# A change to a kernel

A Trainium2 kernel in raw Bass. Each change is traced through the code before it is run; then its result is given, and at the end why.

## The inputs

From the reference program:

~~~python
kernel_name = 'mk_decoder_postln_d1_seqx_r8_c645d6'
~~~

The reference program's inputs, by name, type and shape:

~~~text
x: float32 [32, 64, 256]
ctx_512: float32 [32, 64, 64]
L0_attn_w_q: float32 [256, 256]
L0_attn_w_k: float32 [256, 256]
L0_attn_w_v: float32 [256, 256]
L0_attn_w_o: float32 [256, 256]
L0_ffn_gate_w: float32 [8, 256]
L0_ffn_w1: float32 [8, 128, 256]
L0_ffn_w2: float32 [8, 256, 128]
L0_ffn_w3: float32 [8, 128, 256]
L0_ffn_ws1: float32 [128, 256]
L0_ffn_ws2: float32 [256, 128]
L0_ffn_ws3: float32 [128, 256]
~~~

## The kernel

This version passes the check below. Parts that the changes do not touch are left out, as marked.

~~~python
from contextlib import ExitStack
import concourse.bass as bass
import numpy as np
from concourse import mybir
F32 = mybir.dt.float32
F32R = mybir.dt.float32r
F16 = mybir.dt.float16
BF16 = mybir.dt.bfloat16
ALU = mybir.AluOpType
ACT = mybir.ActivationFunctionType
AX = mybir.AxisListType
RMAX = bass.bass_isa.ReduceOp.max
RADD = bass.bass_isa.ReduceOp.add
P = 128
SEQ = 64
HID = 256
KC = HID // P
NE = 8
NB = 5
SH = 16
SD = HID // SH
SP_ = SH // 2
XP = 16
XD = 8
EPS = 1e-5
QB = 127.0
MAGIC = 12582912.0
TINY = 1e-30
C_IDENT = 0
# ... lines 30 to 39 stand in the diff
    c[:, C_IDENT:C_IDENT + P] = np.eye(P)
    col = np.arange(P)
    for pair in range(SP_):
        for part in range(2):
            c[part * SH + 2 * pair + col // SEQ, C_SELA + pair * P + col] = -1.0
    for pair in range(XP):
# ... lines 46 to 52 stand in the diff
    c[:, C_SIN:C_SIN + SD] = np.concatenate([-np.sin(angle), np.sin(angle)], 1)
    for h in range(2):
        c[:, C_MASKA + h] = (col % 32) // SD == h
    c[:, C_RANK:C_END] = (NE - np.arange(NE)) / (2.0 * NE)
# ... lines 57 to 60 left out
        self.later = not isinstance(base, int) or base > 0
def decoder_layer(nc, x, x_perm, ctx_in, wq, wk, wv, wo, gate, w1, w2, w3, ws1, ws2, ws3, const, out):
    ntiles = x.shape[0]
    with ExitStack() as stack:
        def sb(name, shape, dt=F32):
            return stack.enter_context(nc.sbuf_tensor(name, shape, dt))
# ... lines 67 to 71 left out
        def sig(name, per=1):
            handle = sem(name)
            rises[name] = per
            return handle
        def at(t, handle, n):
            per = rises[handle.name]
            return t.base * per + (t.shift * per + n)
        cst = sb("cst", [P, C_END])
        ident = cst[:, C_IDENT:C_IDENT + P]
        ident16 = sb("ident16", [P, P], F16)
# ... lines 82 to 88 stand in the diff
        wabs = sb("wabs", [P, 4])
        wsum = sb("wsum", [P, 4])
        wscale = sb("wscale", [P, 4])
# ... lines 92 to 97 left out
        score_c = sb("score_c", [P, 1])
        v_c = sb("v_c", [P, 1])
# ... lines 100 to 102 left out
        w13h = sb("w13h", [P, KC, COLS], F32R)
        w13l = sb("w13l", [P, KC, COLS], F32R)
        w2f = sb("w2f", [P, NE + 1, HID])
# ... lines 106 to 115 stand in the diff
        rope_c = sb("rope_c", [P, 2 * HID])
        rope_s = sb("rope_s", [P, 2 * HID])
        rope = sb("rope", [P, 2 * HID])
        qk_parts = sb("qk_parts", [P, 2 * SP_, 4, 32], F16)
        gvd = sb("gvd", [P, 2])
        vA = sb("vA", [P, 2, SP_, 2, SD + 1])
        qs = sb("qs", [P, SP_, P], F16)
        ks = sb("ks", [P, SP_, 2, 2, SEQ], F16)
# ... lines 124 to 126 left out
        probsA = sb("probsA", [P, SP_, P])
        rsA = sb("rsA", [P, SH])
        att = sb("att", [P, HID])
        rnd2 = sb("rnd2", [P, HID])
        xq2 = sb("xq2", [P, HID], BF16)
        xq2T = sb("xq2T", [P, KC, P], BF16)
        resA = sb("resA", [P, HID])
        stA = sb("stA", [P, 12])
        x1 = sb("x1", [P, HID])
        ctxt = sb("ctxt", [P, SEQ])
        ctxd = sb("ctxd", [P, 2, SEQ])
        gb = sb("gb", [P, 8])
        call = sb("call", [P, 1])
        cnorm = sb("cnorm", [P, SEQ])
        c_parts = sb("c_parts", [P, 8 * (P + XD)], F16)
# ... lines 142 to 145 left out
        mB = sb("mB", [P, 2 * XP])
        mpB = sb("mpB", [P, P], BF16)
# ... lines 148 to 151 left out
        resB = sb("resB", [P, HID])
        stB = sb("stB", [P, 12])
# ... lines 154 to 164 left out
        resC = sb("resC", [P, HID])
        stC = sb("stC", [P, 12])
        y = sb("y", [P, HID])
        PA = [bank("PA0"), bank("PA1")]
# ... lines 169 to 172 left out
        ld_att, ld_ffn, ld_cst = sem("ld_att"), sem("ld_ffn"), sem("ld_cst")
        set_up = sem("set_up")
        cst16 = sem("cst16")
# ... lines 176 to 193 stand in the diff
        ctxt_ld, ctxd_ld = sig("ctxt_ld", 16), sig("ctxd_ld", 32)
        cmax_ready, call_ready, cscale, c_ready = sig("cmax_ready"), sig("call_ready"), sig("cscale", 3), sig("c_ready")
        c_high = sig("c_high")
        vB_ready, x1_hi, x1_lo = sig("vB_ready"), sig("x1_hi"), sig("x1_lo")
        xs_ps, cs_ps, xs_ready, cs_ready = sig("xs_ps"), sig("cs_ps"), sig("xs_ready"), sig("cs_ready")
        sB_ps, mB_done, mhB_ready, mpB_ready = sig("sB_ps", 4), sig("mB_done", 4), sig("mhB_ready"), sig("mpB_ready")
        mTB_ps, mTB_ready = sig("mTB_ps"), sig("mTB_ready")
        eB_ps, probsB_ready, oB_ps = sig("eB_ps", 4), sig("probsB_ready", 4), sig("oB_ps")
        rsB_ready, attB_ready, resB_ready = sig("rsB_ready"), sig("attB_ready"), sig("resB_ready")
        bnB, varB_ready, epsB, powB, rstdB_ready, x2_ready = (sig("bnB"), sig("varB_ready"), sig("epsB"), sig("powB"), sig("rstdB_ready"),
                                                        sig("x2_ready"))
        xT_ps, xTh_ready, xTl_ready = sig("xT_ps"), sig("xTh_ready"), sig("xTl_ready")
        gate_th, route, s_ready, sh_ready = sig("gate_th"), sig("route", 5), sig("s_ready"), sig("sh_ready")
        up_ps, th_ready, u_ready = sig("up_ps", NB), sig("th_ready", NB), sig("u_ready", NB)
        h_ready, hT_ps = sig("h_ready", NB), sig("hT_ps", NB)
        hTh_ready, hTl_ready, down_ps = sig("hTh_ready", NB), sig("hTl_ready", NB), sig("down_ps", NB)
        resC_ready, bnC, varC_ready = sig("resC_ready"), sig("bnC"), sig("varC_ready")
        epsC, powC, rstdC_ready, y_ready, y_out = sig("epsC"), sig("powC"), sig("rstdC_ready"), sig("y_ready"), sig("y_out", 16)
        held = {}
        def settle(eng):
            if eng not in held:
                held[eng] = sem(f"held{len(held)}")
            eng.sem_inc(held[eng], 1)
        def chain(eng, t, handle):
            count = [0]
            def link(ins):
                count[0] += 1
                ins.then_inc(handle, 1)
                eng.wait_ge(handle, at(t, handle, count[0]))
            return link
        def twice(ap, n):
            return ap.rearrange("p (n o d) -> p n o d", n=n, o=1).broadcast_to([P, n, 2, 32])
        def each(ap, n, d):
            return ap.rearrange("p (n o) -> p n o", o=1).broadcast_to([P, n, d])
        def heads(ap, d):
            return ap.rearrange("p (h d) -> p h d", d=d)
        LEFT_HI, LEFT_LO = slice(0, 3, 2), slice(1, 4, 2)
        RIGHT_HI, RIGHT_LO = slice(0, 4, 3), slice(1, 3)
        def width(n):
            return P if n == 0 else 2 * P
# ... lines 234 to 253 left out
        def _(sp):
            sp.dma_start(cst[:], const).then_inc(ld_cst, 16)
            for n, w in enumerate((wq, wk, wv, wo)):
                sp.dma_start(watt[:, n], w).then_inc(ld_att, 16)
            def load_x(t):
                if t.later:
                    sp.wait_ge(xq_ready, at(t, xq_ready, 0))
                sp.dma_start(xin[:], rows(x, t)).then_inc(xin_ld, 16)
            def load_residual(t):
                if t.later:
                    sp.wait_ge(resA_ready, at(t, resA_ready, 0))
                sp.dma_start(xres[:], rows(x_perm, t)).then_inc(xres_ld, 16)
            def load_context(t):
                if t.later:
                    sp.wait_ge(c_ready, at(t, c_ready, 0))
                sp.dma_start(ctxt[:], rows(ctx_in, t)).then_inc(ctxt_ld, 16)
# ... lines 270 to 312 left out
            sp.wait_ge(y_out, 16 * ntiles)
        FFN_LOADS = 16 * (4 * KC + 3)
        @block.vector
# ... lines 316 to 321 stand in the diff
            V.memset(c_parts[:], 0.0)
            V.memset(vB[:], 0.0).then_inc(set_up, 1)
            dve.wait_ge(set_up, 1)
            V.memset(vA[0:SEQ, :, :, 0, SD:SD + 1], 1.0)
            V.memset(vA[SEQ:P, :, :, 1, SD:SD + 1], 1.0)
            V.memset(vB[0:SEQ, :, :, 0, XD:XD + 1], 1.0)
            V.memset(vB[SEQ:P, :, :, 1, XD:XD + 1], 1.0).then_inc(set_up, 1)
            dve.wait_ge(ld_att, 64)
            V.tensor_reduce(wabs[:], watt[:].rearrange("p w k n -> p w (k n)"), axis=AX.X, op=ALU.add,
# ... lines 331 to 338 left out
            wlink(V.tensor_scalar(wscale[:], wsum[:], 1.0 / (HID * HID), EPS, ALU.mult, ALU.add))
            wlink(V.reciprocal(winv[:], wscale[:]))
            dest = (wqk[:, :, 0:HID], wqk[:, :, HID:2 * HID], wv_t[:], wo_t[:])
            for k in range(4):
                wlink(V.tensor_scalar(wround[:], watt[:, k].rearrange("p k n -> p (k n)"), winv[:, k:k + 1], MAGIC,
                                      ALU.mult, ALU.add))
                wlink(V.tensor_scalar(wround[:], wround[:], MAGIC, 1.0, ALU.subtract, ALU.min))
                wlink(V.tensor_scalar(dest[k], wround[:].rearrange("p (k n) -> p k n", k=KC), -1.0, None, ALU.max))
            src = wqk[:].rearrange("p k (h two d) -> p (k h) two d", two=2, d=SD // 2)
            rot = wqk_rot[:].rearrange("p k (h two d) -> p (k h) two d", two=2, d=SD // 2)
            V.tensor_copy(rot[:, :, 0], src[:, :, 1])
            V.tensor_copy(rot[:, :, 1], src[:, :, 0])
            wlink(V.tensor_tensor(score_c[:], wscale[:, 0:1], wscale[:, 1:2], ALU.mult))
# ... lines 352 to 360 stand in the diff
            def quantise(t):
                link = chain(dve, t, quant)
# ... lines 363 to 386 stand in the diff
                for k, (dst, table) in enumerate(((rope_c, cos), (rope_s, sin))):
                    dve.wait_ge(qk_ps, at(t, qk_ps, k + 1))
# ... lines 389 to 410 stand in the diff
                    dve.wait_ge(eA_ps, at(t, eA_ps, 0))
                V.tensor_scalar(ks[:, :, :, 0].rearrange("p h b t -> p (h b) t"), heads(PA[1][:].bitcast(F16), SEQ),
                                cst[:, C_MASKA:C_MASKA + 1], None, ALU.mult).then_inc(ks_even, 1)
            def maxima_a(t):
                for k in range(2):
# ... lines 416 to 425 stand in the diff
                dve.wait_ge(oA_ps, at(t, oA_ps, 1))
                o = heads(PA[0][:, 0:SH * (SD + 1)], SD + 1)
# ... lines 428 to 441 stand in the diff
                if t.later:
                    dve.wait_ge(x1_ready, at(t, x1_ready, 0))
# ... lines 444 to 472 stand in the diff
                    dve.wait_ge(eB_ps, at(t, eB_ps, 0))
                V.tensor_copy(cs[:].rearrange("p c b h t -> p (c b h t)"), PB[1][:].bitcast(F16)).then_inc(cs_ready, 1)
            def maxima_b(t, ks_):
                for k in ks_:
# ... lines 477 to 489 stand in the diff
                V.reciprocal(rsB[:].rearrange("p (h o) -> p h o", o=1), o[:, :, XD:XD + 1]).then_inc(rsB_ready, 1)
                dve.wait_ge(rsB_ready, at(t, rsB_ready, 1))
                if t.later:
                    dve.wait_ge(resB_ready, at(t, resB_ready, 0))
                V.tensor_tensor(heads(attB[:], XD), o[:, :, 0:XD], each(rsB[:], 2 * XP, XD),
                                ALU.mult).then_inc(attB_ready, 1)
            def x_low(t):
                dve.wait_ge(xTh_ready, at(t, xTh_ready, 1))
                V.tensor_tensor(xTl[:], TR[:, 0:HID].rearrange("p (k t) -> p k t", k=KC), xTh[:].bitcast(F32),
                                ALU.subtract).then_inc(xTl_ready, 1)
            def top2(t):
                link = chain(dve, t, route)
                scores, top, key, ktop = rt[:, 0], rt[:, 1], rt[:, 2], rt[:, 3]
                rank = cst[:, C_RANK:C_RANK + NE]
                dve.wait_ge(gate_th, at(t, gate_th, 1))
                link(V.tensor_scalar(scores, tanh_g[:], 0.5, 0.5, ALU.mult, ALU.add))
                settle(dve)
                link(V.max(top, scores))
                link(V.scalar_tensor_tensor(out=key, in0=scores, scalar=top[:, 1:2], in1=rank,
                                            op0=ALU.is_equal, op1=ALU.mult))
                link(V.scalar_tensor_tensor(out=key, in0=scores, scalar=top[:, 1:2], in1=key,
                                            op0=ALU.is_gt, op1=ALU.add))
                settle(dve)
                link(V.max(ktop, key))
                if t.later:
                    dve.wait_ge(th_ready, at(t, th_ready, 0))
                V.scalar_tensor_tensor(out=gate_s[:, 0], in0=key, scalar=ktop[:, 1:2], in1=scores,
                                       op0=ALU.is_ge, op1=ALU.mult).then_inc(s_ready, 1)
                dve.wait_ge(s_ready, at(t, s_ready, 1))
                V.tensor_scalar(gate_s[:, 1], gate_s[:, 0], 0.5, None, ALU.mult)
                V.tensor_tensor(gate_s[:, 2], gate_s[:, 0], gate_s[:, 0], ALU.mult).then_inc(sh_ready, 1)
            def gated(t, n):
                w, k = width(n), n % 2
# ... lines 523 to 528 stand in the diff
                if n == 0:
                    V.tensor_tensor(hh[:, k, 0:w], UP[k][:, w:2 * w], ug[:, k, 0:w], ALU.mult).then_inc(h_ready, 1)
                else:
                    if n == 1:
                        dve.wait_ge(sh_ready, at(t, sh_ready, 1))
                    for e in range(2):
                        ex = 2 * (n - 1) + e
                        last = V.scalar_tensor_tensor(out=hh[:, k, e * P:(e + 1) * P], in0=UP[k][:, w + e * P:w + (e + 1) * P],
                                                      scalar=gate_s[:, 2, ex:ex + 1], in1=ug[:, k, e * P:(e + 1) * P],
                                                      op0=ALU.mult, op1=ALU.mult)
                    last.then_inc(h_ready, 1)
            def h_low(t, n):
                w, k = width(n), n % 2
                dve.wait_ge(hTh_ready, at(t, hTh_ready, n + 1))
                V.tensor_tensor(hTl[:, k, 0:w], TR[:, 0:w], hTh[:, k, 0:w].bitcast(F32),
                                ALU.subtract).then_inc(hTl_ready, 1)
            def residual_c(t):
                dve.wait_ge(down_ps, at(t, down_ps, NB))
                if t.later:
# ... lines 548 to 573 stand in the diff
                    mask_k(a)
                if b:
                    copy_context(b)
# ... lines 577 to 604 stand in the diff
            dve.wait_ge(ld_cst, 16)
            dve.wait_ge(cst16, 1)
            run(dve, turn)
        @block.scalar
        def _(act):
            S = nc.scalar
            act.wait_ge(ld_cst, 16)
            S.copy(ident16[:], ident)
            S.copy(identb[:], ident)
            S.copy(selA[:], cst[:, C_SELA:C_SELB])
            S.copy(selB[:], cst[:, C_SELB:C_DUP]).then_inc(cst16, 1)
            def ffn_high_parts():
                act.wait_ge(ld_ffn, FFN_LOADS)
                S.copy(w13h[:], w13[:])
# ... lines 619 to 624 stand in the diff
                    act.wait_ge(v_ps, at(t, v_ps, 0))
                S.copy(xqT[:], PA[0][:, 0:P].bitcast(BF16).rearrange("p (k t) -> p k t", k=KC)).then_inc(xqT_ready, 1)
            def qk_high(t):
                act.wait_ge(rope_sum, at(t, rope_sum, 1))
                if t.later:
                    act.wait_ge(ks_ps, at(t, ks_ps, 0))
# ... lines 631 to 643 stand in the diff
                    act.wait_ge(eA_ps, at(t, eA_ps, 0))
                S.copy(qs[:], heads(PA[0][:].bitcast(F16), P)).then_inc(qs_ready, 1)
                act.wait_ge(ks_even, at(t, ks_even, 1))
                S.activation(ks[:, :, :, 1].rearrange("p h b t -> p (h b) t"), heads(PA[1][:].bitcast(F16), SEQ), ACT.Copy,
                             scale=cst[:, C_MASKA + 1:C_MASKA + 2]).then_inc(ks_odd, 1)
            def copy_maxima_a(t):
# ... lines 650 to 652 left out
                S.copy(mTA[:], PA[0][:, 0:P // 2].bitcast(BF16)).then_inc(mTA_ready, 1)
            def exp_a(t):
                if t.later:
                    act.wait_ge(oA_ps, at(t, oA_ps, 0))
                for k in range(2):
                    act.wait_ge(eA_ps, at(t, eA_ps, k + 1))
                    S.activation(probsA[:, 4 * k:4 * k + 4].rearrange("p h t -> p (h t)"), PA[k][:], ACT.Exp,
                                 scale=ga[:, 5:6]).then_inc(probsA_ready, 1)
            def copy_xq2T(t):
                act.wait_ge(xq2T_ps, at(t, xq2T_ps, 1))
                if t.later:
                    act.wait_ge(wo_ps, at(t, wo_ps, 0))
                S.copy(xq2T[:], TR[:, 0:P].bitcast(BF16).rearrange("p (k t) -> p k t", k=KC)).then_inc(xq2T_ready, 1)
            def norm_a(t):
                act.wait_ge(rstdA_ready, at(t, rstdA_ready, 1))
                if t.later:
                    act.wait_ge(x1_lo, at(t, x1_lo, 0))
                    act.wait_ge(resB_ready, at(t, resB_ready, 0))
                    act.wait_ge(xs_ps, at(t, xs_ps, 0))
                normalise(x1[:], resA[:], stA).then_inc(x1_ready, 1)
                normalise(x_parts[:, :, LEFT_HI], twice(resA[:], 8), stA).then_inc(x1_hi, 1)
            def copy_stacks_b(t):
# ... lines 675 to 677 left out
                S.copy(xs[:], heads(PB[0][:].bitcast(F16), P)).then_inc(xs_ready, 1)
            def copy_maxima_b(t):
                act.wait_ge(mTB_ps, at(t, mTB_ps, 1))
                if t.later:
                    act.wait_ge(eB_ps, at(t, eB_ps, 0))
                S.copy(mTB[:], PB[0][:, 0:P // 2].bitcast(BF16)).then_inc(mTB_ready, 1)
            def exp_b(t, banks):
                if t.later and 0 in banks:
                    act.wait_ge(oB_ps, at(t, oB_ps, 0))
                for k in banks:
                    act.wait_ge(eB_ps, at(t, eB_ps, k + 1))
                    S.activation(probsB[:, 4 * k:4 * k + 4].rearrange("p h t -> p (h t)"), PB[k % 2][:], ACT.Exp,
                                 scale=gb[:, 3:4]).then_inc(probsB_ready, 1)
            def x_high(t):
# ... lines 692 to 694 left out
                S.copy(xTh[:], TR[:, 0:HID].rearrange("p (k t) -> p k t", k=KC)).then_inc(xTh_ready, 1)
            def norm_b(t):
                act.wait_ge(rstdB_ready, at(t, rstdB_ready, 1))
                if t.later:
                    act.wait_ge(xT_ps, at(t, xT_ps, 0))
                    act.wait_ge(resC_ready, at(t, resC_ready, 0))
                normalise(x2[:], resB[:], stB).then_inc(x2_ready, 1)
            def norm_c(t):
# ... lines 703 to 705 left out
                normalise(y[:], resC[:], stC).then_inc(y_ready, 1)
            def gate_tanh(t):
# ... lines 708 to 710 left out
                S.activation(tanh_g[:], UP[0][:, 2 * P:2 * P + NE], ACT.Tanh, scale=0.5).then_inc(gate_th, 1)
            def tanh_up(t, n):
# ... lines 713 to 718 left out
                for e in range(w // P):
                    ex = 2 * (n - 1) + e
                    last = S.activation(th[:, k, e * P:(e + 1) * P], UP[k][:, e * P:(e + 1) * P], ACT.Tanh,
                                        scale=gate_s[:, 1, ex:ex + 1] if n else 0.5)
                last.then_inc(th_ready, 1)
            def h_high(t, n):
# ... lines 725 to 728 left out
                S.copy(hTh[:, k, 0:w], TR[:, 0:w]).then_inc(hTh_ready, 1)
            def turn(n, a, b, c, d):
# ... lines 731 to 770 left out
                    exp_b(b, (0, 1))
                if c:
                    tanh_up(c, 4)
# ... lines 774 to 779 stand in the diff
            G = nc.gpsimd
            pool.wait_ge(wabs_ready, 1)
            G.partition_all_reduce(wsum[:], wabs[:], P, RADD).then_inc(wsum_ready, 1)
            pool.wait_ge(wsum_ready, 1)
            pool.wait_ge(set_up, 2)
            def ffn_low_parts():
                pool.wait_ge(ffn_hi, 1)
                G.tensor_tensor(w13l[:], w13[:], w13h[:].bitcast(F32), ALU.subtract)
                G.tensor_tensor(w2l[:], w2f[:], w2h[:].bitcast(F32), ALU.subtract).then_inc(ffn_lo, 1)
            def rstd(t, var_ready, st, eps_added, powered, rstd_ready):
                pool.wait_ge(var_ready, at(t, var_ready, 1))
                settle(pool)
                G.tensor_scalar(st[:, 9:10], st[:, 6:7], -1.0, None, ALU.mult)
                G.tensor_scalar(st[:, 7:8], st[:, 7:8], EPS, None, ALU.add).then_inc(eps_added, 1)
                pool.wait_ge(eps_added, at(t, eps_added, 1))
                G.tensor_tensor(st[:, 8:9], st[:, 7:8], neghalf[:], ALU.pow).then_inc(powered, 1)
                pool.wait_ge(powered, at(t, powered, 1))
                G.tensor_tensor(st[:, 10:11], st[:, 9:10], st[:, 8:9], ALU.mult).then_inc(rstd_ready, 1)
            def largest_g(t):
                pool.wait_ge(g_ready, at(t, g_ready, 1))
                if t.later:
                    pool.wait_ge(scales, at(t, scales, 0))
# ... lines 802 to 812 stand in the diff
                                qk_parts[:, SP_:2 * SP_, RIGHT_HI], ALU.subtract).then_inc(k_lo, 1)
            def largest_c(t):
                pool.wait_ge(cmax_ready, at(t, cmax_ready, 1))
                if t.later:
                    pool.wait_ge(c_ready, at(t, c_ready, 0))
# ... lines 818 to 823 stand in the diff
                if t.later:
                    pool.wait_ge(oB_ps, at(t, oB_ps, 0))
                settle(pool)
                for h in range(2):
                    for b in range(2):
                        last = G.tensor_copy(vB[h * SEQ:(h + 1) * SEQ, b, :, h, 0:XD],
                                             ctxd[h * SEQ:(h + 1) * SEQ, b].rearrange(
                                                 "p (q two d) -> p q two d", two=2, d=XD)[:, :, h])
                last.then_inc(vB_ready, 1)
                pool.wait_ge(vB_ready, at(t, vB_ready, 1))
            def x1_low(t):
                pool.wait_ge(x1_hi, at(t, x1_hi, 1))
                G.tensor_tensor(x_parts[:, :, LEFT_LO], twice(x1[:], 8), x_parts[:, :, LEFT_HI],
                                ALU.subtract).then_inc(x1_lo, 1)
            def residual_b(t):
                pool.wait_ge(attB_ready, at(t, attB_ready, 1))
                if t.later:
                    pool.wait_ge(x2_ready, at(t, x2_ready, 0))
# ... lines 842 to 852 stand in the diff
                    rstd(b, varA_ready, stA, epsA, powA, rstdA_ready)
                    x1_low(b)
                    context_v(b)
                if d:
                    rstd(d, varC_ready, stC, epsC, powC, rstdC_ready)
# ... lines 858 to 863 left out
        def _(pe):
            T = nc.tensor
# ... lines 866 to 868 left out
            def transpose_xq(t):
                pe.wait_ge(xq_ready, at(t, xq_ready, 1))
                if t.later:
                    pe.wait_ge(att_ready, at(t, att_ready, 0))
                for k in range(KC):
                    last = T.transpose(PA[0][:, 0:P].bitcast(BF16)[:, k * P:(k + 1) * P], xq[:, k * P:(k + 1) * P], identb[:])
                last.then_inc(xqT_ps, 1)
            def project_qk(t):
                pe.wait_ge(xqT_ready, at(t, xqT_ready, 1))
                for n, w in enumerate((wqk, wqk_rot)):
                    for k in range(KC):
                        last = T.matmul(PA[n][:], xqT[:, k], w[:, k], start=(k == 0), stop=(k == KC - 1))
                    last.then_inc(qk_ps, 1)
            def project_v(t):
                pe.wait_ge(rope_ready, at(t, rope_ready, 2))
                for b in range(2):
                    for h in range(2):
                        for k in range(KC):
# ... lines 887 to 900 stand in the diff
                last.then_inc(ks_ps, 1)
                for pair in range(SP_):
                    last = T.transpose(PA[0][:].bitcast(F16)[:, pair * P:(pair + 1) * P],
                                       qk_parts[:, pair].rearrange("p a d -> p (a d)"), ident16[:])
                last.then_inc(qs_ps, 1)
            def scores_a(t):
                pe.wait_ge(qs_ready, at(t, qs_ready, 1))
                pe.wait_ge(ks_odd, at(t, ks_odd, 1))
                for pair in range(SP_):
                    for b in range(2):
                        first = pair % 4 * P
                        last = T.matmul(PA[pair // 4][b * SEQ:(b + 1) * SEQ, first:first + P],
                                        qs[:, pair, b * SEQ:(b + 1) * SEQ], ks[:, pair, b].rearrange("p h t -> p (h t)"),
# ... lines 914 to 916 left out
            def transpose_maxima_a(t):
                pe.wait_ge(mpA_ready, at(t, mpA_ready, 1))
                T.transpose(PA[0][:, 0:P // 2].bitcast(BF16), mpA[:], identb[:]).then_inc(mTA_ps, 1)
            def exponents_a(t):
                pe.wait_ge(mTA_ready, at(t, mTA_ready, 1))
                for pair in range(SP_):
# ... lines 923 to 931 left out
            def attend_a(t):
                pe.wait_ge(probsA_ready, at(t, probsA_ready, 2))
# ... lines 934 to 939 left out
                last.then_inc(oA_ps, 1)
            def transpose_xq2(t, older):
                pe.wait_ge(xq2_ready, at(t, xq2_ready, 1))
# ... lines 943 to 946 left out
                last.then_inc(xq2T_ps, 1)
# ... lines 948 to 952 left out
            def stack_context(t):
                pe.wait_ge(c_ready, at(t, c_ready, 1))
                if t.later:
                    pe.wait_ge(probsB_ready, at(t, probsB_ready, 0))
# ... lines 957 to 961 left out
                last.then_inc(cs_ps, 1)
# ... lines 963 to 970 left out
            def scores_b(t, banks):
# ... lines 972 to 974 left out
                for n in banks:
                    if n >= 2:
                        pe.wait_ge(mB_done, at(t, mB_done, n - 1))
# ... lines 978 to 984 left out
            def transpose_maxima_b(t):
                pe.wait_ge(mpB_ready, at(t, mpB_ready, 1))
                T.transpose(PB[0][:, 0:P // 2].bitcast(BF16), mpB[:], identb[:]).then_inc(mTB_ps, 1)
            def exponents_b(t, banks):
                if 0 in banks:
                    pe.wait_ge(mTB_ready, at(t, mTB_ready, 1))
                for n in banks:
                    if n >= 2:
                        pe.wait_ge(probsB_ready, at(t, probsB_ready, n - 1))
                    for hp in range(4 * n, 4 * n + 4):
                        c, cg, half = hp // 8, hp // 2, hp % 2
# ... lines 996 to 1002 left out
            def attend_b(t):
                pe.wait_ge(probsB_ready, at(t, probsB_ready, 4))
# ... lines 1005 to 1013 left out
            parts = [(a, w, k) for a, w in ((xTh, 0), (xTl, 0), (xTh, 1)) for k in range(KC)]
            def transpose_x2(t, younger, older):
                pe.wait_ge(x2_ready, at(t, x2_ready, 1))
                if younger:
                    pe.wait_ge(resA_ready, at(younger, resA_ready, 1))
# ... lines 1019 to 1041 left out
            def down(t, m):
                pe.wait_ge(hTl_ready, at(t, hTl_ready, m + 1))
                if m == 0 and t.later:
                    pe.wait_ge(resC_ready, at(t, resC_ready, 0))
# ... lines 1046 to 1147 left out
~~~

## The check

Each version is built for the chip and then run in the instruction-level simulator with its race detector on. The run must end, and the outputs must be finite and agree with the reference within bounds. A version can fail by a data race, a semaphore race, a deadlock, NaN or inf, wrong values, a read of memory that it has not written, or a refusal by the build. The simulator fills memory that was never written with NaN and refuses most reads of bytes that still belong to an earlier tile.

## Change 1, to the kernel above

~~~diff
--- before.py
+++ after.py
@@ -30,10 +30,11 @@
 C_SELA = C_IDENT + P
 C_SELB = C_SELA + SP_ * P
 C_DUP = C_SELB + XP * P
-C_COS = C_DUP + 2 * P
+C_COS = C_DUP + P
 C_SIN = C_COS + SD
 C_MASKA = C_SIN + SD
-C_RANK = C_MASKA + 2
+C_HALF = C_MASKA + 2
+C_RANK = C_HALF + 2
 C_END = C_RANK + NE
 def constants():
     c = np.zeros((P, C_END), np.float32)
@@ -46,7 +47,8 @@
         for part in range(2):
             c[part * 2 * XP + 2 * pair + col // SEQ, C_SELB + pair * P + col] = -1.0
     for b in range(2):
-        c[b * SEQ + col % SEQ, C_DUP + b * P + col] = 1.0
+        c[b * SEQ + col % SEQ, C_DUP + col] = 1.0
+        c[b * SEQ:(b + 1) * SEQ, C_HALF + b] = 1.0
     inv_freq = (1.0 / np.float32(10000.0) ** (np.arange(0, SD, 2, dtype=np.float32) / np.float32(SD))).astype(np.float32)
     angle = np.outer(np.arange(P) % SEQ, inv_freq).astype(np.float32)
     c[:, C_COS:C_COS + SD] = np.cos(np.concatenate([angle, angle], 1))
@@ -82,7 +84,7 @@
         identb = sb("identb", [P, P], BF16)
         selA = sb("selA", [P, SP_ * P], BF16)
         selB = sb("selB", [P, XP * P], BF16)
-        dup = cst[:, C_DUP:C_DUP + 2 * P]
+        dup = cst[:, C_DUP:C_DUP + P]
         cos = cst[:, C_COS:C_COS + SD]
         sin = cst[:, C_SIN:C_SIN + SD]
         watt = sb("watt", [P, 4, KC, HID])
@@ -106,10 +108,12 @@
         w2h = sb("w2h", [P, NE + 1, HID], F32R)
         w2l = sb("w2l", [P, NE + 1, HID], F32R)
         neghalf = sb("neghalf", [P, 1])
+        negone = sb("negone", [P, 1])
         xin = sb("xin", [P, HID])
         xres = sb("xres", [P, HID])
         ga = sb("ga", [P, 12])
         gall = sb("gall", [P, 1])
+        gv = sb("gv", [P, 2])
         rnd = sb("rnd", [P, HID])
         xq = sb("xq", [P, HID], BF16)
         xqT = sb("xqT", [P, KC, P], BF16)
@@ -176,18 +180,20 @@
         wabs_ready, wsum_ready, wchain = sem("wabs_ready"), sem("wsum_ready"), sem("wchain")
         watt_ready, ffn_hi, ffn_lo = sem("watt_ready"), sem("ffn_hi"), sem("ffn_lo")
         xin_ld, xres_ld = sig("xin_ld", 16), sig("xres_ld", 16)
-        quant, g_ready, gall_ready, xq_ready = sig("quant", 4), sig("g_ready"), sig("gall_ready"), sig("xq_ready")
+        quant, g_ready, gall_ready, xq_ready = sig("quant", 3), sig("g_ready"), sig("gall_ready"), sig("xq_ready")
+        ginv = sig("ginv")
         xqT_ps, xqT_ready = sig("xqT_ps"), sig("xqT_ready")
-        scales = sig("scales", 2)
+        rnd_ready, rnd2_ready = sig("rnd_ready"), sig("rnd2_ready")
+        scales = sig("scales")
         qk_ps, rope_ready, rope_sum = sig("qk_ps", 2), sig("rope_ready", 2), sig("rope_sum")
         qk_hi, q_lo, k_lo = sig("qk_hi", 2), sig("q_lo"), sig("k_lo")
-        v_ps, gvd_ready, v_even, v_odd = sig("v_ps"), sig("gvd_ready"), sig("v_even"), sig("v_odd")
+        v_ps, gvd_ready, v_ready = sig("v_ps"), sig("gvd_ready"), sig("v_ready")
         qs_ps, ks_ps, qs_ready = sig("qs_ps"), sig("ks_ps"), sig("qs_ready")
         ks_even, ks_odd = sig("ks_even"), sig("ks_odd")
         sA_ps, mA_done, mhA_ready, mpA_ready = sig("sA_ps", 2), sig("mA_done", 2), sig("mhA_ready"), sig("mpA_ready")
         mTA_ps, mTA_ready = sig("mTA_ps"), sig("mTA_ready")
         eA_ps, probsA_ready, oA_ps = sig("eA_ps", 2), sig("probsA_ready", 2), sig("oA_ps")
-        rsA_ready, att_ready, quant2 = sig("rsA_ready"), sig("att_ready"), sig("quant2", 4)
+        rsA_ready, att_ready, quant2 = sig("rsA_ready"), sig("att_ready"), sig("quant2", 3)
         xq2_ready, xq2T_ps, xq2T_ready, wo_ps = sig("xq2_ready"), sig("xq2T_ps"), sig("xq2T_ready"), sig("wo_ps")
         resA_ready, bnA, varA_ready = sig("resA_ready"), sig("bnA"), sig("varA_ready")
         epsA, powA, rstdA_ready, x1_ready = sig("epsA"), sig("powA"), sig("rstdA_ready"), sig("x1_ready")
@@ -316,6 +322,7 @@
         def _(dve):
             V = nc.vector
             V.memset(neghalf[:], -0.5)
+            V.memset(negone[:], -1.0)
             V.memset(mpA[:], 0.0)
             V.memset(mpB[:], 0.0)
             V.memset(vA[:], 0.0)
@@ -352,9 +359,10 @@
             wlink(V.tensor_scalar(score_c[:], score_c[:], 1.0 / (QB * QB * SD ** 0.5), None, ALU.mult))
             wlink(V.tensor_scalar(v_c[:], wscale[:, 2:3], 1.0 / QB, None, ALU.mult))
             V.tensor_scalar(o_c[:], wscale[:, 3:4], 1.0 / QB, None, ALU.mult).then_inc(watt_ready, 1)
-            def statistics(t, st, res, res_ready, bn, var_ready):
+            def sums(t, st, res, res_ready, bn):
                 dve.wait_ge(res_ready, at(t, res_ready, 1))
                 V.bn_stats(st[:, 0:6], res[:]).then_inc(bn, 1)
+            def mean_variance(t, st, bn, var_ready):
                 dve.wait_ge(bn, at(t, bn, 1))
                 settle(dve)
                 V.bn_aggr(st[:, 6:8], st[:, 0:6]).then_inc(var_ready, 1)
@@ -363,24 +371,13 @@
                 dve.wait_ge(xin_ld, at(t, xin_ld, 16))
                 link(V.tensor_reduce(ga[:, 0:1], xin[:], axis=AX.X, op=ALU.max, apply_absolute_value=True))
                 if t.later:
-                    dve.wait_ge(gall_ready, at(t, gall_ready, 0))
+                    dve.wait_ge(scales, at(t, scales, 0))
                 V.tensor_scalar(ga[:, 1:2], ga[:, 0:1], EPS, None, ALU.add).then_inc(g_ready, 1)
                 link(V.tensor_scalar(ga[:, 2:3], ga[:, 0:1], EPS, 1.0 / QB, ALU.add, ALU.mult))
                 link(V.reciprocal(ga[:, 2:3], ga[:, 2:3]))
-                link(V.tensor_scalar(rnd[:], xin[:], ga[:, 2:3], MAGIC, ALU.mult, ALU.add))
-                if t.later:
-                    dve.wait_ge(xqT_ps, at(t, xqT_ps, 0))
-                V.tensor_scalar(xq[:], rnd[:], MAGIC, None, ALU.subtract).then_inc(xq_ready, 1)
-            def token_scales(t):
-                link = chain(dve, t, scales)
-                dve.wait_ge(gall_ready, at(t, gall_ready, 1))
-                if t.later:
-                    dve.wait_ge(probsA_ready, at(t, probsA_ready, 0))
-                    dve.wait_ge(v_ps, at(t, v_ps, 0))
-                V.tensor_scalar(ga[:, 5:6], gall[:], gall[:, 0:1], score_c[:, 0:1], ALU.mult, ALU.mult)
-                link(V.reciprocal(ga[:, 3:4], gall[:]))
-                V.tensor_scalar(ga[:, 6:7], ga[:, 1:2], v_c[:, 0:1], None, ALU.mult)
-                link(V.tensor_tensor(ga[:, 4:5], ga[:, 1:2], ga[:, 3:4], ALU.mult))
+                if t.later:
+                    dve.wait_ge(xq_ready, at(t, xq_ready, 0))
+                V.tensor_scalar(rnd[:], xin[:], ga[:, 2:3], MAGIC, ALU.mult, ALU.add).then_inc(rnd_ready, 1)
             def rope_parts(t):
                 if t.later:
                     dve.wait_ge(rope_sum, at(t, rope_sum, 0))
@@ -389,22 +386,6 @@
                     V.scalar_tensor_tensor(out=heads(dst[:], SD), in0=heads(PA[k][:], SD), scalar=ga[:, 4:5],
                                            in1=table.rearrange("p (o d) -> p o d", o=1).broadcast_to([P, 2 * SH, SD]),
                                            op0=ALU.mult, op1=ALU.mult).then_inc(rope_ready, 1)
-            def q_low(t):
-                dve.wait_ge(qk_hi, at(t, qk_hi, 1))
-                V.tensor_tensor(qk_parts[:, 0:SP_, LEFT_LO], twice(rope[:, 0:HID], SP_), qk_parts[:, 0:SP_, LEFT_HI],
-                                ALU.subtract).then_inc(q_lo, 1)
-            def v_heads(t):
-                dve.wait_ge(v_ps, at(t, v_ps, 1))
-                if t.later:
-                    dve.wait_ge(v_odd, at(t, v_odd, 0))
-                V.tensor_copy(gvd[:], PA[1][:, 0:2]).then_inc(gvd_ready, 1)
-                dve.wait_ge(gvd_ready, at(t, gvd_ready, 1))
-                if t.later:
-                    dve.wait_ge(oA_ps, at(t, oA_ps, 0))
-                for b in range(2):
-                    last = V.tensor_scalar(vA[0:SEQ, b, :, 0, 0:SD], heads(PA[0][0:SEQ, b * P:(b + 1) * P], SD),
-                                           gvd[0:SEQ, b:b + 1], None, ALU.mult)
-                last.then_inc(v_even, 1)
             def mask_k(t):
                 dve.wait_ge(ks_ps, at(t, ks_ps, 1))
                 if t.later:
@@ -416,10 +397,12 @@
                     dve.wait_ge(sA_ps, at(t, sA_ps, k + 1))
                     V.tensor_reduce(mA[:, k * 8:k * 8 + 8], heads(PA[k][:], SEQ), axis=AX.X,
                                     op=ALU.max).then_inc(mA_done, 1)
+            def high_maxima_a(t):
                 dve.wait_ge(mA_done, at(t, mA_done, 2))
                 if t.later:
                     dve.wait_ge(mTA_ps, at(t, mTA_ps, 0))
                 V.tensor_copy(mpA[:, 0:SH], mA[:]).then_inc(mhA_ready, 1)
+            def low_maxima_a(t):
                 dve.wait_ge(mhA_ready, at(t, mhA_ready, 1))
                 V.tensor_tensor(mpA[:, SH:2 * SH], mA[:], mpA[:, 0:SH], ALU.subtract).then_inc(mpA_ready, 1)
             def normalise_a(t):
@@ -428,14 +411,16 @@
                 V.reciprocal(rsA[:].rearrange("p (h o) -> p h o", o=1), o[:, :, SD:SD + 1]).then_inc(rsA_ready, 1)
                 dve.wait_ge(rsA_ready, at(t, rsA_ready, 1))
                 V.tensor_tensor(heads(att[:], SD), o[:, :, 0:SD], each(rsA[:], SH, SD), ALU.mult).then_inc(att_ready, 1)
+            def quantise_att(t):
                 dve.wait_ge(att_ready, at(t, att_ready, 1))
                 link = chain(dve, t, quant2)
                 link(V.tensor_reduce(ga[:, 8:9], att[:], axis=AX.X, op=ALU.max, apply_absolute_value=True))
                 link(V.tensor_scalar(ga[:, 9:10], ga[:, 8:9], EPS, 1.0 / QB, ALU.add, ALU.mult))
                 link(V.reciprocal(ga[:, 9:10], ga[:, 9:10]))
                 V.tensor_scalar(ga[:, 10:11], ga[:, 8:9], EPS, o_c[:, 0:1], ALU.add, ALU.mult)
-                link(V.tensor_scalar(rnd2[:], att[:], ga[:, 9:10], MAGIC, ALU.mult, ALU.add))
-                V.tensor_scalar(xq2[:], rnd2[:], MAGIC, None, ALU.subtract).then_inc(xq2_ready, 1)
+                if t.later:
+                    dve.wait_ge(xq2_ready, at(t, xq2_ready, 0))
+                V.tensor_scalar(rnd2[:], att[:], ga[:, 9:10], MAGIC, ALU.mult, ALU.add).then_inc(rnd2_ready, 1)
             def residual_a(t):
                 dve.wait_ge(wo_ps, at(t, wo_ps, 1))
                 dve.wait_ge(xres_ld, at(t, xres_ld, 16))
@@ -444,29 +429,12 @@
                     dve.wait_ge(x1_hi, at(t, x1_hi, 0))
                 V.scalar_tensor_tensor(out=resA[:], in0=TR[:, 0:HID], scalar=ga[:, 10:11], in1=xres[:],
                                        op0=ALU.mult, op1=ALU.add).then_inc(resA_ready, 1)
-                statistics(t, stA, resA, resA_ready, bnA, varA_ready)
             def context_max(t):
                 dve.wait_ge(ctxt_ld, at(t, ctxt_ld, 16))
                 if t.later:
                     dve.wait_ge(call_ready, at(t, call_ready, 0))
                 V.tensor_reduce(gb[:, 0:1], ctxt[:], axis=AX.X, op=ALU.max,
                                 apply_absolute_value=True).then_inc(cmax_ready, 1)
-            def context_parts(t):
-                link = chain(dve, t, cscale)
-                dve.wait_ge(call_ready, at(t, call_ready, 1))
-                if t.later:
-                    dve.wait_ge(probsB_ready, at(t, probsB_ready, 0))
-                    dve.wait_ge(cs_ps, at(t, cs_ps, 0))
-                link(V.tensor_scalar(gb[:, 1:2], call[:], TINY, None, ALU.max))
-                V.tensor_scalar(gb[:, 3:4], gb[:, 1:2], XD ** -0.5, None, ALU.mult)
-                link(V.reciprocal(gb[:, 2:3], gb[:, 1:2]))
-                link(V.tensor_scalar(cnorm[:], ctxt[:], gb[:, 2:3], None, ALU.mult))
-                parts = c_parts[:].rearrange("p (g w) -> p g w", w=P + XD)[:, :, 0:P].rearrange(
-                    "p g (a d) -> p g a d", a=4)[:, :, :, 0:XD]
-                source = cnorm[:].rearrange("p (g o d) -> p g o d", o=1, d=XD).broadcast_to([P, 8, 2, XD])
-                V.tensor_copy(parts[:, :, RIGHT_HI], source).then_inc(c_high, 1)
-                dve.wait_ge(c_high, at(t, c_high, 1))
-                V.tensor_tensor(parts[:, :, RIGHT_LO], source, parts[:, :, RIGHT_HI], ALU.subtract).then_inc(c_ready, 1)
             def copy_context(t):
                 dve.wait_ge(cs_ps, at(t, cs_ps, 1))
                 if t.later:
@@ -477,13 +445,14 @@
                     dve.wait_ge(sB_ps, at(t, sB_ps, k + 1))
                     V.tensor_reduce(mB[:, k * 8:k * 8 + 8], heads(PB[k % 2][:], SEQ), axis=AX.X,
                                     op=ALU.max).then_inc(mB_done, 1)
-                if 3 in ks_:
-                    dve.wait_ge(mB_done, at(t, mB_done, 4))
-                    if t.later:
-                        dve.wait_ge(mTB_ps, at(t, mTB_ps, 0))
-                    V.tensor_copy(mpB[:, 0:2 * XP], mB[:]).then_inc(mhB_ready, 1)
-                    dve.wait_ge(mhB_ready, at(t, mhB_ready, 1))
-                    V.tensor_tensor(mpB[:, 2 * XP:4 * XP], mB[:], mpB[:, 0:2 * XP], ALU.subtract).then_inc(mpB_ready, 1)
+            def high_maxima_b(t):
+                dve.wait_ge(mB_done, at(t, mB_done, 4))
+                if t.later:
+                    dve.wait_ge(mTB_ps, at(t, mTB_ps, 0))
+                V.tensor_copy(mpB[:, 0:2 * XP], mB[:]).then_inc(mhB_ready, 1)
+            def low_maxima_b(t):
+                dve.wait_ge(mhB_ready, at(t, mhB_ready, 1))
+                V.tensor_tensor(mpB[:, 2 * XP:4 * XP], mB[:], mpB[:, 0:2 * XP], ALU.subtract).then_inc(mpB_ready, 1)
             def normalise_b(t):
                 dve.wait_ge(oB_ps, at(t, oB_ps, 1))
                 o = heads(PB[0][:, 0:2 * XP * (XD + 1)], XD + 1)
@@ -523,6 +492,8 @@
                 dve.wait_ge(th_ready, at(t, th_ready, n + 1))
                 V.scalar_tensor_tensor(out=ug[:, k, 0:w], in0=th[:, k, 0:w], scalar=1.0, in1=UP[k][:, 0:w],
                                        op0=ALU.add, op1=ALU.mult).then_inc(u_ready, 1)
+            def times_up(t, n):
+                w, k = width(n), n % 2
                 dve.wait_ge(u_ready, at(t, u_ready, n + 1))
                 if t.later or n >= 2:
                     dve.wait_ge(hT_ps, at(t, hT_ps, max(n - 1, 0)))
@@ -548,26 +519,28 @@
                     dve.wait_ge(y_ready, at(t, y_ready, 0))
                 V.scalar_tensor_tensor(out=resC[:], in0=ACC[:, 0:HID], scalar=0.5, in1=x2[:],
                                        op0=ALU.mult, op1=ALU.add).then_inc(resC_ready, 1)
-                statistics(t, stC, resC, resC_ready, bnC, varC_ready)
             def turn(n, a, b, c, d):
                 if a:
-                    token_scales(a)
                     rope_parts(a)
                 if c:
                     normalise_b(c)
                 if d:
                     h_low(d, 4)
                 if a:
-                    v_heads(a)
-                    q_low(a)
-                if c:
-                    statistics(c, stB, resB, resB_ready, bnB, varB_ready)
+                    pass
+                if c:
+                    sums(c, stB, resB, resB_ready, bnB)
+                    mean_variance(c, stB, bnB, varB_ready)
                 if b:
                     residual_a(b)
+                    sums(b, stA, resA, resA_ready, bnA)
+                    mean_variance(b, stA, bnA, varA_ready)
                 if d:
                     residual_c(d)
-                if b:
-                    context_parts(b)
+                    sums(d, stC, resC, resC_ready, bnC)
+                    mean_variance(d, stC, bnC, varC_ready)
+                if b:
+                    pass
                 if c:
                     x_low(c)
                 if a:
@@ -577,28 +550,38 @@
                 if c:
                     top2(c)
                     gated(c, 0)
+                    times_up(c, 0)
                 if a:
                     maxima_a(a)
+                    high_maxima_a(a)
+                    low_maxima_a(a)
                 if c:
                     gated(c, 1)
+                    times_up(c, 1)
                     h_low(c, 0)
                 if b:
                     maxima_b(b, (0, 1))
                 if c:
                     gated(c, 2)
+                    times_up(c, 2)
                 if b:
                     maxima_b(b, (2, 3))
+                    high_maxima_b(b)
+                    low_maxima_b(b)
                 if c:
                     h_low(c, 1)
                 if a:
                     context_max(a)
                 if c:
                     gated(c, 3)
+                    times_up(c, 3)
                     h_low(c, 2)
                 if a:
                     normalise_a(a)
+                    quantise_att(a)
                 if c:
                     gated(c, 4)
+                    times_up(c, 4)
                     h_low(c, 3)
                 if n:
                     quantise(n)
@@ -619,6 +602,16 @@
                 S.copy(w2h[:], w2f[:]).then_inc(ffn_hi, 1)
             def normalise(dst, res, st):
                 return S.activation(dst, res, ACT.Identity, scale=st[:, 8:9], bias=st[:, 10:11])
+            def round_x(t):
+                act.wait_ge(rnd_ready, at(t, rnd_ready, 1))
+                if t.later:
+                    act.wait_ge(xqT_ps, at(t, xqT_ps, 0))
+                S.activation(xq[:], rnd[:], ACT.Copy, bias=-MAGIC).then_inc(xq_ready, 1)
+            def round_att(t):
+                act.wait_ge(rnd2_ready, at(t, rnd2_ready, 1))
+                if t.later:
+                    act.wait_ge(xq2T_ps, at(t, xq2T_ps, 0))
+                S.activation(xq2[:], rnd2[:], ACT.Copy, bias=-MAGIC).then_inc(xq2_ready, 1)
             def copy_xqT(t):
                 act.wait_ge(xqT_ps, at(t, xqT_ps, 1))
                 if t.later:
@@ -631,13 +624,17 @@
                 S.copy(qk_parts[:, 0:SP_, LEFT_HI], twice(rope[:, 0:HID], SP_)).then_inc(qk_hi, 1)
                 S.copy(qk_parts[:, SP_:2 * SP_, RIGHT_HI], twice(rope[:, HID:2 * HID], SP_)).then_inc(qk_hi, 1)
             def v_heads(t):
-                act.wait_ge(v_even, at(t, v_even, 1))
+                act.wait_ge(v_ps, at(t, v_ps, 1))
+                S.copy(gvd[:], PA[1][:, 0:2]).then_inc(gvd_ready, 1)
+                act.wait_ge(gvd_ready, at(t, gvd_ready, 1))
                 if t.later:
                     act.wait_ge(oA_ps, at(t, oA_ps, 0))
-                for b in range(2):
-                    last = S.activation(vA[SEQ:P, b, :, 1, 0:SD], heads(PA[0][SEQ:P, b * P:(b + 1) * P], SD),
-                                        ACT.Copy, scale=gvd[SEQ:P, b:b + 1])
-                last.then_inc(v_odd, 1)
+                for h in range(2):
+                    half = slice(h * SEQ, (h + 1) * SEQ)
+                    for b in range(2):
+                        last = S.activation(vA[half, b, :, h, 0:SD], heads(PA[0][half, b * P:(b + 1) * P], SD),
+                                            ACT.Copy, scale=gvd[half, b:b + 1])
+                last.then_inc(v_ready, 1)
             def copy_stacks_a(t):
                 act.wait_ge(qs_ps, at(t, qs_ps, 1))
                 if t.later:
@@ -774,6 +771,10 @@
                     h_high(c, 3)
                 if b:
                     exp_b(b, (2, 3))
+                if a:
+                    round_att(a)
+                if n:
+                    round_x(n)
             run(act, turn, ffn_high_parts)
         @block.gpsimd
         def _(pool):
@@ -802,11 +803,27 @@
                 settle(pool)
                 G.partition_all_reduce(gall[:], ga[:, 1:2], P, RMAX).then_inc(gall_ready, 1)
                 pool.wait_ge(gall_ready, at(t, gall_ready, 1))
+            def token_scales(t):
+                pool.wait_ge(gall_ready, at(t, gall_ready, 1))
+                if t.later:
+                    pool.wait_ge(probsA_ready, at(t, probsA_ready, 0))
+                    pool.wait_ge(rope_ready, at(t, rope_ready, 0))
+                    pool.wait_ge(v_ps, at(t, v_ps, 0))
+                settle(pool)
+                G.tensor_scalar(ga[:, 5:6], gall[:], gall[:, 0:1], score_c[:, 0:1], ALU.mult, ALU.mult)
+                G.tensor_scalar(gv[:], cst[:, C_HALF:C_HALF + 2], ga[:, 1:2], v_c[:, 0:1], ALU.mult, ALU.mult)
+                G.tensor_tensor(ga[:, 3:4], gall[:], negone[:], ALU.pow).then_inc(ginv, 1)
+                pool.wait_ge(ginv, at(t, ginv, 1))
+                G.tensor_tensor(ga[:, 4:5], ga[:, 1:2], ga[:, 3:4], ALU.mult).then_inc(scales, 1)
             def add_rope(t):
                 pool.wait_ge(rope_ready, at(t, rope_ready, 2))
                 if t.later:
-                    pool.wait_ge(q_lo, at(t, q_lo, 0))
+                    pool.wait_ge(qk_hi, at(t, qk_hi, 0))
                 G.tensor_tensor(rope[:], rope_c[:], rope_s[:], ALU.add).then_inc(rope_sum, 1)
+            def q_low(t):
+                pool.wait_ge(qk_hi, at(t, qk_hi, 1))
+                G.tensor_tensor(qk_parts[:, 0:SP_, LEFT_LO], twice(rope[:, 0:HID], SP_), qk_parts[:, 0:SP_, LEFT_HI],
+                                ALU.subtract).then_inc(q_lo, 1)
             def k_low(t):
                 pool.wait_ge(qk_hi, at(t, qk_hi, 2))
                 G.tensor_tensor(qk_parts[:, SP_:2 * SP_, RIGHT_LO], twice(rope[:, HID:2 * HID], SP_),
@@ -818,6 +835,26 @@
                 settle(pool)
                 G.partition_all_reduce(call[:], gb[:, 0:1], P, RMAX).then_inc(call_ready, 1)
                 pool.wait_ge(call_ready, at(t, call_ready, 1))
+            def context_parts(t):
+                pool.wait_ge(call_ready, at(t, call_ready, 1))
+                if t.later:
+                    pool.wait_ge(probsB_ready, at(t, probsB_ready, 0))
+                    pool.wait_ge(cs_ps, at(t, cs_ps, 0))
+                settle(pool)
+                G.tensor_scalar(gb[:, 1:2], call[:], TINY, None, ALU.add).then_inc(cscale, 1)
+                G.tensor_scalar(gb[:, 3:4], call[:], XD ** -0.5, None, ALU.mult)
+                pool.wait_ge(cscale, at(t, cscale, 1))
+                G.tensor_tensor(gb[:, 2:3], gb[:, 1:2], negone[:], ALU.pow).then_inc(cscale, 1)
+                pool.wait_ge(cscale, at(t, cscale, 2))
+                G.tensor_tensor(cnorm[:], ctxt[:], gb[:, 2:3].broadcast_to([P, SEQ]), ALU.mult).then_inc(cscale, 1)
+                parts = c_parts[:].rearrange("p (g w) -> p g w", w=P + XD)[:, :, 0:P].rearrange(
+                    "p g (a d) -> p g a d", a=4)[:, :, :, 0:XD]
+                source = cnorm[:].rearrange("p (g o d) -> p g o d", o=1, d=XD).broadcast_to([P, 8, 2, XD])
+                pool.wait_ge(cscale, at(t, cscale, 3))
+                settle(pool)
+                G.tensor_copy(parts[:, :, RIGHT_HI], source).then_inc(c_high, 1)
+                pool.wait_ge(c_high, at(t, c_high, 1))
+                G.tensor_tensor(parts[:, :, RIGHT_LO], source, parts[:, :, RIGHT_HI], ALU.subtract).then_inc(c_ready, 1)
             def context_v(t):
                 pool.wait_ge(ctxd_ld, at(t, ctxd_ld, 32))
                 pool.wait_ge(x1_lo, at(t, x1_lo, 1))
@@ -842,11 +879,15 @@
                 G.tensor_tensor(resB[:], attB[:], x1[:], ALU.add).then_inc(resB_ready, 1)
             def turn(n, a, b, c, d):
                 if a:
+                    token_scales(a)
                     add_rope(a)
                 if c:
                     residual_b(c)
                 if a:
+                    q_low(a)
                     k_low(a)
+                if b:
+                    context_parts(b)
                 if c:
                     rstd(c, varB_ready, stB, epsB, powB, rstdB_ready)
                 if b:
@@ -887,14 +928,12 @@
                             T.matmul(PA[0][h * SEQ:(h + 1) * SEQ, b * P:(b + 1) * P], xqT[:, k, b * SEQ:(b + 1) * SEQ],
                                      wv_t[:, k].rearrange("p (h two d) -> p h two d", two=2, d=SD)[:, :, h],
                                      start=(k == 0), stop=(k == KC - 1))
-                pe.wait_ge(scales, at(t, scales, 2))
-                for b in range(2):
-                    last = T.matmul(PA[1][:, b:b + 1], dup[:, b * P:(b + 1) * P], ga[:, 6:7], start=True, stop=True)
-                last.then_inc(v_ps, 1)
+                pe.wait_ge(scales, at(t, scales, 1))
+                T.matmul(PA[1][:, 0:2], dup, gv[:], start=True, stop=True).then_inc(v_ps, 1)
             def stack_a(t):
                 pe.wait_ge(q_lo, at(t, q_lo, 1))
                 pe.wait_ge(k_lo, at(t, k_lo, 1))
-                pe.wait_ge(v_odd, at(t, v_odd, 1))
+                pe.wait_ge(v_ready, at(t, v_ready, 1))
                 for pair in range(SP_):
                     last = T.transpose(PA[1][:].bitcast(F16)[:, pair * P:(pair + 1) * P],
                                        qk_parts[:, SP_ + pair].rearrange("p a d -> p (a d)"), ident16[:])
~~~

### Trace

**Step 1. Hunks in order.**
- Constants: `C_DUP` shrinks from 2·P to P columns; `C_HALF` (two columns) is inserted before `C_RANK`; `dup` is now [P, P].
- Buffers: `negone` [P,1] and `gv` [P,2] are added.
- Semaphores: `quant` and `quant2` go 4→3, `scales` 2→1. `ginv`, `rnd_ready`, `rnd2_ready` and `v_ready` are new. `v_even` and `v_odd` go.
- Vector: memset of `negone`; `statistics` is split in two; `quantise` ends at `rnd`; `token_scales`, `q_low`, `v_heads` and `context_parts` leave; the maxima, `gated` and attention quantisation are split.
- Scalar: `round_x` and `round_att` are new; `v_heads` takes both halves.
- Pool: `token_scales`, `q_low` and `context_parts` arrive; the `add_rope` wait changes.
- Tensor: one `dup` matmul with N=2 into `PA[1][:, 0:2]`, after `scales` reaches 1.

**Step 2. Constants and the new matmul.** Does `dup` with `gv` give the old numbers? `dup[k, m]` is 1 where k%64 = m%64, so each m meets k = m%64 and k = 64 + m%64. `gv[k, b]` is `C_HALF+b` times `ga[:,1:2]` times `v_c`, zero outside half b. Output (m, b) is therefore the scale of token b·64 + m%64, as before. `C_RANK:C_END` still has NE columns, and `cst[:, C_SELB:C_DUP]` keeps its XP·P columns. Values agree.

**Step 3. `quantise` and `round_x`.** The links are reduce, scale and reciprocal: three, matching `sig("quant", 3)`. `rnd` is overwritten only after `wait_ge(xq_ready, at(t, xq_ready, 0))`, so the previous `round_x` has read it. `xq` is overwritten after `xqT_ps`. Reloading `xin` waits on `xq_ready`, which follows `rnd_ready`, which follows the last read of `xin`. The activation computes in + bias in fp32; subtracting MAGIC yields integers up to 127, exact in bf16.

**Step 4. `quantise_att`.** Three links again. `ga[:,10:11]` carries no increment, but the next instruction on that queue increments `rnd2_ready`, which leads through `xq2_ready`, `xq2T_ps`, `xq2T_ready` and `wo_ps` to `residual_a`'s wait. `rnd2` is protected by `xq2_ready`. These are ordered.

**Step 5. `token_scales` on Pool: its inputs.** `gall` and `ga[:,1:2]` come under `gall_ready`. `negone` and `score_c`/`v_c` are Vector setup writes: `quantise` issues after them on the Vector queue, and its `g_ready` precedes Pool's `gall_ready`. For a later tile, rewriting `ga[:,5:6]` waits for `probsA_ready`, `ga[:,4:5]` for `rope_ready`, and `gv` for `v_ps`. The write-after-read side is covered.

**Step 6. `token_scales`: its readers.** Who waits for the new `scales` before reading each column?
- `gv`: `pe.wait_ge(scales, at(t, scales, 1))` precedes the matmul.
- `ga[:,5:6]`: read by `exp_a`, after `eA_ps`, which descends from `v_ps`, `v_ready` and the stacks, so from that same wait.
- `ga[:,4:5]`: read by `rope_parts` on Vector, as `scalar=ga[:, 4:5]`.

The body of `rope_parts` can be joined up from the listing without a gap. The hunk ends with `if t.later: dve.wait_ge(rope_sum, at(t, rope_sum, 0))`, the loop line and `dve.wait_ge(qk_ps, at(t, qk_ps, k + 1))` are printed, and the next hunk opens inside the `scalar_tensor_tensor`. No wait on `scales` stands there. Formerly `token_scales` ran on this same Vector queue just before, with `link(V.tensor_tensor(ga[:, 4:5], ...))` waiting for its own completion.

**Step 7. Is there an indirect order?** For tile 0, `qk_ps` ≥ 1 comes from `project_qk`, which waits on `xqT_ready`. That comes from `copy_xqT`, from `xqT_ps`, from `transpose_xq`, from `xq_ready`, from `round_x`, from `rnd_ready`, from Vector. No Pool instruction stands in this chain. The branch `g_ready` → `partition_all_reduce` → `gall_ready` → `token_scales` → `scales` forks off and rejoins at `project_v`, which itself first waits for `rope_ready` 2, after the read.

In the first turn that has `a`, Vector's turn begins with `rope_parts(0)`, and `qk_ps` is the only wait in it. Some Tensor, Scalar and run-driver lines are left out, but Pool's `token_scales(a)` heads its own turn, and none of its printed consumers feeds Vector before `rope_parts`. The Trainium skill's overview says the engines have independent instruction streams synchronised only through semaphores, so the Pool write of `ga[:,4:5]` and the Vector read are unordered.

On tile 0 the column has no earlier writer, so a Vector read that arrives first takes never-written bytes; on later tiles it would take the previous tile's scale. Which comes first in time depends on the cross-partition reduce against the transposes and matmuls. The missing order does not depend on timing.

**Step 8. `v_heads` on Scalar.** `gvd` is copied after `v_ps` and waited on through `gvd_ready`. Both halves start at partition 0 or 64, shapes [64, 8, 16] on both sides. `stack_a` waits `v_ready` before overwriting either bank; `oA_ps` protects `vA`. Nothing open.

**Step 9. `q_low` and `add_rope`.** `rope` is read by Scalar (two `qk_hi` rises) and by Pool itself. `add_rope` waits for all the earlier `qk_hi`, and Pool's reads are covered by `q_lo` and `k_lo`: `stack_a` waits for both before the next tile's `project_qk`, which leads through `qk_ps` to the `rope_ready` that `add_rope` waits for. `LEFT_LO` is written after `qk_hi` 1, which follows `copy_stacks_a`'s earlier wait on `qs_ps`, so the old transposes are done.

**Step 10. `context_parts` on Pool.** `cscale` rises three times, waited at 1, 2 and 3. `gb[:,3:4]` precedes later increments leading to `c_ready`, and `stack_context` waits for that before `exp_b` can read it. Adding TINY instead of taking the maximum changes ordinary values negligibly. No PSUM operand appears in any moved Pool instruction.

**Step 11. Split maxima and `times_up`.** Each call pair in `turn` keeps the old order, and `mhA_ready`, `mhB_ready` and `u_ready` are still waited. `round_att` and `round_x` close the Scalar turn, and of Scalar's counts Vector's `quantise` needs only earlier `xq_ready`; no cycle shows in the printed lines.

**Step 12. Weighing.** One fault stands: `rope_parts` reads `ga[:,4:5]` with nothing ordering it after Pool's write. It holds on every schedule, from the first tile. NaN from the unwritten column is a possible consequence, dependent on timing, so it ranks below the race. The forecast is that the race detector reports an unordered write and read of `ga`.

Verdict before the run: it fails with a data race (chance of passing: 4 in 100).

### Result

The version read memory that it had not written, or went out of bounds.

~~~text
RuntimeError: Attempt to read data for sbuf tensor ga (id: 34) accessed memory that's uninitialized
~~~

## Trying a fix

Steps 6 and 7 found this fault. The message names `ga` (id 34); the likely read is column 4 as `scalar=ga[:, 4:5]` on tile 0, before Pool wrote it. `rope_parts` must wait for `scales` at 1, which the final `ga[:, 4:5]` write raises.

~~~diff
--- before.py
+++ after.py
@@ -380,4 +380,5 @@
                 V.tensor_scalar(rnd[:], xin[:], ga[:, 2:3], MAGIC, ALU.mult, ALU.add).then_inc(rnd_ready, 1)
             def rope_parts(t):
+                dve.wait_ge(scales, at(t, scales, 1))
                 if t.later:
                     dve.wait_ge(rope_sum, at(t, rope_sum, 0))
~~~

The wait puts both Vector reads of `ga[:, 4:5]` after Pool's write. Pool's `token_scales` heads its turn and needs only `gall_ready` and earlier tiles' counts, so no cycle shows; its next rise follows `rope_ready`, so the count is safe. The printed readers of `gv` and `gb` are already ordered. What remains is a second fault behind the first, perhaps a deadlock from `round_att` at the Scalar turn's end against Tensor's left-out turn order. Chance of passing: 85 in 100.

The patched version passed the check.

The run confirms that the one added wait is enough for the check, and the feared `round_att` deadlock did not appear; no chip ran the patched version. The wait cures the fault and keeps the whole change. It gives up `rope_parts` starting before Pool's scales; a wait just before the first read would serve too. The forecast's "needs only `gall_ready` and earlier tiles' counts" omits `ginv`, which `token_scales` itself raises.

## Why change 1 failed

The deciding rule is in the Trainium skill's overview: engines run independently and synchronise only through semaphores. In the passing kernel `token_scales` stood just before `rope_parts` on Vector, and its last `link` waited for the write to complete, so `rope_parts` needed no wait of its own. A chip could be harmed too, since Vector could use leftover bytes or, on a later tile, the previous tile's scale (not run).

The trace in hindsight. Steps 6 and 7 reached the right lines; step 12 misjudged the report. It ranked the missing order first as "the race" because it "holds on every schedule", and put the unwritten column below it as "dependent on timing". That assumed the race report would come before the refusal of the read.

Step 7 had already written that on tile 0 the column "has no earlier writer". A Vector read that arrives first is refused at once, likely before Pool's write is there to be paired with it. The printed code pointed to that order: after `g_ready`, Pool still has a reduction across all partitions, two `tensor_scalar` instructions, the `pow`, a `ginv` wait and the multiply, and nothing makes Vector wait for them. The exact times were not worked out.

Step 12's "NaN" was also not the outcome reported: the run stopped at the read itself. The trace named no second fault, and the patched version showed none.

To carry over. When a producer moves to another engine, list every reader of each column it writes and find what orders that reader after the write: a wait of its own, or a chain of waits through other engines, as `exp_a` has for `ga[:,5:6]`. If a reader left without such an order is likely to reach the bytes on the first tile before any writer has, forecast the refused read ahead of the race report.
